# A change to a kernel

A Trainium2 kernel in raw Bass. Each change is traced through the code before it is run; then its result is given, and at the end why.

## The inputs

From the reference program:

~~~python
kernel_name = 'mk_flamingo_gated_d4_seqx_r8_9c19eb'
~~~

The reference program's inputs, by name, type and shape:

~~~text
x: float32 [8, 128, 128]
ctx_1024: float32 [8, 77, 128]
fside_Bx16xSxS2_0: float32 [8, 16, 128, 77]
fside_SxS2_0: float32 [128, 77]
mask_BxS2_bf0: bool [8, 77]
mask_BxS2_bk1: bool [8, 77]
g_xattn: float32 [4]
g_ffn: float32 [4]
L0_xattn_Wq: float32 [128, 128]
L0_xattn_bq: float32 [128]
L0_xattn_Wk: float32 [128, 128]
L0_xattn_bk: float32 [128]
L0_xattn_Wv: float32 [128, 128]
L0_xattn_bv: float32 [128]
L0_xattn_Wo: float32 [128, 128]
L0_xattn_bo: float32 [128]
L0_ffn_router_w: float32 [128, 7]
L0_ffn_routing_bias: float32 [7]
L0_ffn_shared_gate: float32 [128, 352]
L0_ffn_shared_up: float32 [128, 352]
L0_ffn_shared_down: float32 [352, 128]
L0_ffn_routed_gate: float32 [7, 128, 352]
L0_ffn_routed_up: float32 [7, 128, 352]
L0_ffn_routed_down: float32 [7, 352, 128]
L1_xattn_Wq: float32 [128, 128]
L1_xattn_bq: float32 [128]
L1_xattn_Wk: float32 [128, 128]
L1_xattn_bk: float32 [128]
L1_xattn_Wv: float32 [128, 128]
L1_xattn_bv: float32 [128]
L1_xattn_Wo: float32 [128, 128]
L1_xattn_bo: float32 [128]
L1_ffn_router_w: float32 [128, 8]
L1_ffn_up_w: float32 [7, 128, 512]
L1_ffn_gate_w: float32 [7, 128, 512]
L1_ffn_down_w: float32 [7, 512, 128]
L1_ffn_shared_up_w: float32 [128, 512]
L1_ffn_shared_gate_w: float32 [128, 512]
L1_ffn_shared_down_w: float32 [512, 128]
L2_xattn_ln_gamma: float32 [128]
L2_xattn_ln_beta: float32 [128]
L2_xattn_w_q: float32 [128, 1024]
L2_xattn_w_kv: float32 [128, 2048]
L2_xattn_w_out: float32 [1024, 128]
L2_xattn_b_out: float32 [128]
L2_xattn_gate: float32 [1]
L2_ffn_router_w: float32 [8, 128]
L2_ffn_gate_w: float32 [8, 128, 256]
L2_ffn_gate_b: float32 [8, 256]
L2_ffn_up_w: float32 [8, 128, 256]
L2_ffn_up_b: float32 [8, 256]
L2_ffn_down_w: float32 [8, 256, 128]
L2_ffn_down_b: float32 [8, 128]
L3_xattn_Wq: float32 [128, 512]
L3_xattn_Wkv: float32 [128, 1024]
L3_xattn_Wo: float32 [512, 128]
L3_xattn_ln_x_g: float32 [128]
L3_xattn_ln_x_b: float32 [128]
L3_xattn_ln_l_g: float32 [128]
L3_xattn_ln_l_b: float32 [128]
L3_xattn_ln_o_g: float32 [128]
L3_xattn_ln_o_b: float32 [128]
L3_ffn_W_router: float32 [128, 8]
L3_ffn_b_router: float32 [8]
L3_ffn_W1: float32 [8, 128, 512]
L3_ffn_b1: float32 [8, 512]
L3_ffn_W2: float32 [8, 512, 128]
L3_ffn_b2: float32 [8, 128]
~~~

## The kernel

This version passes the check below. Parts that the changes do not touch are left out, as marked.

~~~python
from contextlib import ExitStack
import concourse.bass as bass
from concourse import mybir
F32 = mybir.dt.float32
BF16 = mybir.dt.bfloat16
F32R = mybir.dt.float32r
U8 = mybir.dt.uint8
ACT = mybir.ActivationFunctionType
ALU = mybir.AluOpType
AX = mybir.AxisListType
B, S, D, SK = 8, 128, 128, 77
SP = SK + 1
T = B * S
HALF = T // 2
E = 8
# ... lines 16 to 24 left out
(BQ0, BK0, BV0, BO0, BQ1, BK1, BV1, BO1, G2, B2, BO2, XG3, XB3, LG3, LB3, OG3, OB3) = range(17)
# ... lines 26 to 39 left out
GUESS = (-0.035, 1.02)
EVALS = 3
TURNS = EVALS + 1
FILLS = (3, 2, 2)
GROUP = 2
# ... lines 45 to 50 stand in the diff
def build(nc, a, out):
    ctx = ExitStack()
    with ctx:
        def sb(name, shape, dt=F32):
            return ctx.enter_context(nc.sbuf_tensor(name, shape, dt))
# ... lines 56 to 58 left out
        xn = sb("xn", [D, T])
# ... lines 60 to 65 left out
        tg = sb("tg", [128, NROW])
        bad = sb("bad", [1, 1])
        bad_i = sb("bad_i", [1, 1], mybir.dt.int32)
        identr = sb("identr", [128, 128], F32R)
        tiny = sb("tiny", [128, 1])
# ... lines 71 to 76 stand in the diff
        keep = sb("keep", [128, B, SK], U8)
        bias1 = sb("bias1", [128, B, SP])
        mrow = sb("mrow", [1, B, SK], BF16)
        onerow = sb("onerow", [1, 128], BF16)
        wa = [sb(f"wa{i}", [D, n]) for i, n in enumerate((512, 512, 4096, 2048))]
        sq = sb("sq", [128, 2, HALF])
        lnv = sb("lnv", [128, 2, HALF])
        rstd = sb("rstd", [128, 2, HALF])
# ... lines 85 to 87 left out
        sel = sb("sel", [128, E, 128], BF16)
        identb = sb("identb", [128, 128], BF16)
# ... lines 90 to 138 left out
        with ExitStack() as wide:
# ... lines 140 to 147 left out
            ot = sb_wide("ot", [128, 1024])
            kw2 = kw[:, 0:8 * B * SK].rearrange("p (c b s) -> p c b s", c=8, s=SK)
            kw3 = kw[:].rearrange("p (c b s) -> p c b s", c=4, s=KEYS[3])
            vw2 = vw[0:SK, :].rearrange("p (b n) -> p b n", b=B)
# ... lines 152 to 162 left out
        ps = ctx.enter_context(nc.psum_tensor("ps", [128, 8, 512], F32))
# ... lines 164 to 176 left out
        init_v, tanh_s = sem("init_v"), sem("tanh_s")
# ... lines 178 to 182 left out
        x_rdy = sem("x_rdy")
        c_ps, sq_s, var_ps, ln_s, rs_s, xn_s, aff_s = (sem(n) for n in ("c_ps", "sq_s", "var_ps", "ln_s", "rs_s", "xn_s", "aff_s"))
        un_ps, ua_s, uv_s = sem("un_ps"), sem("ua_s"), sem("uv_s")
        s_ps, tm_s, lw_s, e_s, sw_s, rc_s, p_s = (sem(n) for n in ("s_ps", "tm_s", "lw_s", "e_s", "sw_s", "rc_s", "p_s"))
        pt_ps, pt_s, vf_ps, va_s, vv_s, pv_ps, ot_s, out_ps, y_s = (sem(n) for n in (
            "pt_ps", "pt_s", "vf_ps", "va_s", "vv_s", "pv_ps", "ot_s", "out_ps", "y_s"))
# ... lines 189 to 211 left out
        lg_ps, rx_in, rx_s, c3_s, ct_ps, ct_s, cb_ps, cbs_s, gu_ps, g_s, h_s, hd_s, dn_ps, t_sum, pa_s = (sem(n) for n in (
            "lg_ps", "rx_in", "rx_s", "c3_s", "ct_ps", "ct_s", "cb_ps", "cbs_s", "gu_ps", "g_s", "h_s", "hd_s", "dn_ps", "t_sum", "pa_s"))
# ... lines 214 to 217 left out
        LN = []
# ... lines 219 to 222 left out
        def context():
            for i in range(2):
                LN.append((cxf[:, i * CXH:(i + 1) * CXH], cxnf[:, i * CXH:(i + 1) * CXH], CXH, XG3, XB3))
        def ln_pair(src, dst, g=None, b=None):
            at = len(LN)
# ... lines 228 to 242 stand in the diff
        def ln_banks(u):
            return (u % 2, 2 + u % 2)
        def ln_done(eng, u):
            if LN[u][3] is None:
                eng.wait_ge(xn_s, u + 1)
            else:
                eng.wait_ge(aff_s, AFF[u + 1])
        UNIT0 = {2: 0, 3: 19}
        SHADOW = {2: 10, 3: 8}
        GAP = {2: 18, 3: 16}
        AHEAD = {2: 3, 3: 2}
        LATE0 = {2: 0, 3: 10}
        LATE = {2: 2, 3: 1}
        def by_act(l, r):
# ... lines 257 to 262 stand in the diff
            return {2: 0, 3: 5}[l] + b + 1
        def score_at(l, h):
            a, c = h % 2, h // 2
            return (4 * (2 * a + c // 4) + c % 4) if l == 2 else (2 * (2 * a + c // 2) + c % 2)
        def weighed_before(b):
# ... lines 268 to 271 left out
        TABLES = ((rw, "rw"), (fside, "fside"), (pad, "pad"), (keep, "keep"), (sel, "sel"), (identb, "identb"))
# ... lines 273 to 276 left out
        def _(sp):
# ... lines 278 to 298 left out
            for h in range(2):
                sp.wait_ge(x_rdy, 15 + h)
# ... lines 301 to 303 left out
        def _(pe):
            def layernorm_centers(u0, ready=lambda i: None):
                for u in (u0, u0 + 1):
                    src, _, n, _, _ = LN[u]
                    ready(u - u0)
                    pe.matmul(ps[:, ln_banks(u)[0], 0:n], center, src, start=True, stop=True).then_inc(c_ps, 1)
            def center_unit(u):
                src, _, n, _, _ = LN[u]
                pe.matmul(ps[:, ln_banks(u)[0], 0:n], center, src, start=True, stop=True).then_inc(c_ps, 1)
            def spread_unit(u):
                n = LN[u][2]
                pe.wait_ge(sq_s, u + 1)
                pe.matmul(ps[:, ln_banks(u)[1], 0:n], mean, sq[:, u % 2, 0:n], start=True, stop=True).then_inc(var_ps, 1)
            def layernorm_spreads(u0):
                for u in (u0, u0 + 1):
                    n = LN[u][2]
                    pe.wait_ge(sq_s, u + 1)
                    pe.matmul(ps[:, ln_banks(u)[1], 0:n], mean, sq[:, u % 2, 0:n], start=True, stop=True).then_inc(var_ps, 1)
# ... lines 322 to 327 stand in the diff
                elif r == 1:
                    pe.wait_ge(t_sum, 2 * E * l + 2)
                elif r % 2 == 0:
                    pe.wait_ge(ua_s, by_act(l, r))
                else:
                    pe.wait_ge(uv_s, by_dve(l, r))
            def context_unit(l, r):
                unit_free(l, r)
                bank, w = 6 - 2 * (r % 2), wa[l]
                K0, V0 = (1024, 2048) if l == 2 else (512, 1024)
                src, each = (cx, cxf) if l == 2 else (cxn, cxnf)
                for i in range(2):
                    if r < {2: 8, 3: 4}[l]:
                        m = pe.matmul(ps[:, bank + i, 0:CXH], w[:, K0 + r * 128:K0 + r * 128 + 128], each[:, i * CXH:i * CXH + CXH],
                                      start=True, stop=True)
                    elif l == 2:
                        m = pe.matmul(ps[0:SK, bank + i, :], src[:, r - 8, :], w[:, V0 + i * 512:V0 + i * 512 + 512], start=True, stop=True)
                    else:
                        m = pe.matmul(ps[0:SK, bank + i, :], src[:, 2 * (r - 4) + i, :], w[:, V0:V0 + 512], start=True, stop=True)
# ... lines 347 to 353 stand in the diff
                if l == 3 and k >= 2:
                    c0 = 256 * (k - 2)
                for i in range(2):
                    m = pe.matmul(ps[:, bank + i, :], w[:, c0 + i * 128:c0 + i * 128 + 128], xn[:, h * HALF:h * HALF + HALF], start=True, stop=True)
                m.then_inc(un_ps, 1)
            def value_bank(l, b, i, bank):
                if l == 2:
                    return pe.matmul(ps[0:SK, bank, :], cx[:, b, :], wa[2][:, 2048 + i * 512:2048 + i * 512 + 512], start=True, stop=True)
                return pe.matmul(ps[:, bank, :], xn[:, b * S:b * S + S], wa[3][:, 1024:1536], start=True, stop=True)
            def gap_unit(l):
                unit_free(l, GAP[l])
                for i in range(2):
                    m = value_bank(l, 2 if l == 2 else i, i, 6 + i)
                m.then_inc(un_ps, 1)
            def scores(l, b):
                n, nk = B * (l - 2) + b, KEYS[l]
                r = SHADOW[l] + 4 * (b // 4) + 3
# ... lines 371 to 386 left out
            def turn(l, b, k):
# ... lines 388 to 394 left out
                for i in range(4):
                    if l == 2:
                        h, s0, s1 = 4 * k + i, 0, SK
                    else:
                        h, s0, s1 = 4 * (k // 2) + i, *((0, SK) if k % 2 == 0 else (SK, nk))
                    at = score_at(l, h) * nk
                    m = pe.transpose(ps[0:s1 - s0, 4 + k % 2, i * 128:i * 128 + 128], pw[:, b % 3, at + s0:at + s1], ident)
# ... lines 402 to 417 stand in the diff
                    a, c = h % 2, h // 2
# ... lines 419 to 432 stand in the diff
                        o = ps[64 * a:64 * a + 64, 7, c * 128:c * 128 + 128]
                        at = h // 4 * 1024 + h % 4 * 128
                        pe.matmul(o, vc3[:, b, h * d:h * d + d], pt[0:SK, at:at + 128], start=True, stop=False)
                        m = pe.matmul(o, vl3[:, b, h * d:h * d + d], pt[:, at + 512:at + 640], start=False, stop=True)
# ... lines 437 to 449 stand in the diff
                pe.wait_ge(ld_wa[l], 16)
                context_unit(l, 0)
# ... lines 452 to 464 stand in the diff
                token_unit(l, 1, 0)
                scores(l, 0)
                token_unit(l, 1, 1)
                token_unit(l, 1, 2)
# ... lines 469 to 471 left out
                for b in range(B):
# ... lines 473 to 478 left out
                    if l == 2 and late(l, b):
                        late_values(l, b, 0)
                    turn(l, b, 2)
                    turn(l, b, 3)
# ... lines 483 to 488 stand in the diff
                pe.wait_ge(ld_wa[0], 16)
                w = wa[0]
                for h in range(2):
                    pe.matmul(ps[:, 6 + h, 0:CXH], w[:, 128:256], cxf[:, h * CXH:h * CXH + CXH], start=True, stop=True).then_inc(kall_ps, 1)
# ... lines 493 to 496 left out
            def keys_turned():
                pe.wait_ge(kc_s, 1)
                pe.wait_ge(ln_s, 2)
# ... lines 500 to 503 left out
            def sparse_queries():
                for h in range(2):
                    ln_done(pe, LN_A[0] + h)
                    pe.wait_ge(kall_s, h + 1)
                    pe.matmul(ps[:, 6 + h, :], wa[0][:, 0:128], xn[:, h * HALF:h * HALF + HALF], start=True, stop=True).then_inc(qall_ps, 1)
# ... lines 509 to 548 left out
            def final_sums(b):
# ... lines 550 to 554 left out
                for u in range(2):
                    for c in range(4):
                        at = u * 1024 + c * 256
                        m = pe.matmul(ps[32 * c:32 * c + 32, 6, u * 256:u * 256 + 256], ones[0:SK, 0:32], pT[0:SK, b % (2 * GROUP), at:at + 256],
# ... lines 559 to 566 left out
            def flags(g):
                pe.wait_ge(fl_s, GROUP * (g + 1))
                pe.wait_ge(y_s, 1 + max(0, GROUP * g - 2))
# ... lines 570 to 579 left out
            def sparse_project(b):
                pe.wait_ge(o4_s, b + 1)
                pe.wait_ge(wo4_s, 1)
                pe.wait_ge(y_s, 1 + b)
# ... lines 584 to 603 left out
            def free_bank(b, e):
# ... lines 605 to 608 left out
                pe.wait_ge(y_s, 1 + max(0, b - 4 + b % 2))
                return 7
            def attention_sparse():
                keys_turned()
                sparse_queries()
                ln_done(pe, LN_A[0] + 1)
# ... lines 615 to 642 left out
                for u in (LN_C, LN_C + 1):
                    center_unit(u)
                flags(B // GROUP - 1)
                for u in (LN_C, LN_C + 1):
                    spread_unit(u)
# ... lines 648 to 651 left out
                pe.wait_ge(x_rdy, 1)
                pe.wait_ge(xn_s, LN_C + 1)
                center_unit(LN_F[0])
                sparse_project(B - 2)
                spread_unit(LN_F[0])
                sparse_project(B - 1)
                pe.wait_ge(x_rdy, 2)
                pe.wait_ge(xn_s, LN_C + 2)
                center_unit(LN_F[0] + 1)
                spread_unit(LN_F[0] + 1)
# ... lines 662 to 673 stand in the diff
                    pe.wait_ge(k1_s, h + 1)
                    pe.matmul(ps[:, 6 + h, :], wa[1][:, 0:128], xn[:, h * HALF:h * HALF + HALF], start=True, stop=True).then_inc(q1_ps, 1)
            def dense_scores(b, h):
                pe.wait_ge(q1_s, b // 4 + 1)
                pe.wait_ge(km1_s, b + 1)
# ... lines 679 to 715 left out
            def dense_project(b):
                pe.wait_ge(o41_s, b + 1)
                pe.wait_ge(wo1_s, 1)
                pe.wait_ge(y_s, 1 + B + b)
# ... lines 720 to 722 left out
            def attention_dense():
# ... lines 724 to 729 left out
                for b in range(1, B + 1):
# ... lines 731 to 736 left out
                        dense_lower(b, 0)
                    dense_turn(b - 1, 2)
                    dense_turn(b - 1, 3)
                    if b < B:
                        dense_lower(b, 1)
# ... lines 742 to 747 stand in the diff
                    pe.wait_ge(ld_wa[0], 16)
                    attention_sparse()
                    return
                if l == 1:
                    attention_dense()
                    return
                attention_wide(l)
            def experts(l):
                n, H = NC[l], NC[l] * 128
                up, down = H, (2 * H if GATED[l] else H)
                ln_done(pe, LN_F[l])
# ... lines 759 to 761 left out
                def spread(j, b):
                    pe.wait_ge(cbs_s, 4 * j + (2 * E * l + b + 1))
                    j, b = (j + b // 4, b % 4) if isinstance(j, int) else (j, b)
                    e = 2 * j + b // 2
                    w = sel[:, e, :] if isinstance(e, int) else sel[:, bass.ds(e, 1), :].rearrange("p a n -> p (a n)")
# ... lines 767 to 782 left out
                def down_(j, i):
# ... lines 784 to 788 left out
                    if c == 0:
                        pe.wait_ge(t_sum, 4 * j + (2 * E * l + i // n + 1))
# ... lines 791 to 804 left out
                    if k < NU or not last:
                        gate_up(j, k)
                    if i < NU or not last:
                        down_(j, i)
                if l == 0:
# ... lines 810 to 815 stand in the diff
                pe.wait_ge(xl_s, 2 * l + 1)
                for k in range(3):
                    gate_up(0, k)
                step(0, 0)
                pe.wait_ge(c3_s, l + 1)
                c3b = ps[:, 5, :].bitcast(BF16)
                for t in range(B):
                    m = pe.transpose(c3b[0:32, t * 128:t * 128 + 128], c3[:, t, :], identb[:])
# ... lines 824 to 834 left out
            pe.wait_ge(ld_x, 16)
            for l in range(4):
                if l == 0:
                    layernorm_centers(LN_A[0])
# ... lines 839 to 852 stand in the diff
            def layernorm_squares(u0):
                for u in (u0, u0 + 1):
                    n = LN[u][2]
                    act.wait_ge(c_ps, u + 1)
                    act.activation(sq[:, u % 2, 0:n], ps[:, ln_banks(u)[0], 0:n], ACT.Square).then_inc(sq_s, 1)
            def layernorm(u0):
                layernorm_squares(u0)
                layernorm_rest(u0)
            def square_unit(u):
                n = LN[u][2]
                act.wait_ge(c_ps, u + 1)
                act.activation(sq[:, u % 2, 0:n], ps[:, ln_banks(u)[0], 0:n], ACT.Square).then_inc(sq_s, 1)
# ... lines 865 to 880 stand in the diff
                if r < {2: 8, 3: 4}[l]:
                    if l == 2:
                        dst = kw2[:, r, :, :].rearrange("p (i b) s -> p i (b s)", i=2)
                        src = ps[:, bank:bank + 2, 0:CXH]
                    else:
                        dst = kw3[:, r, :, 0:SK].rearrange("p (i b) s -> p i b s", i=2)
                        src = ps[:, bank:bank + 2, 0:CXH].rearrange("p i (b s) -> p i b s", s=SK)
                elif l == 2:
                    dst, src = vw2[:, r - 8, :], ps[0:SK, bank:bank + 2, :]
                else:
                    dst, src = vc3[:, 2 * (r - 4):2 * (r - 4) + 2, :], ps[0:SK, bank:bank + 2, :]
                act.activation(dst, src, ACT.Copy).then_inc(ua_s, 1)
            def token_unit(l, h, k):
                act.wait_ge(un_ps, UNIT0[l] + SHADOW[l] + 4 * h + k + 1)
# ... lines 895 to 897 left out
                else:
                    c = 2 * k if l == 2 else 2 * (k - 2)
                    act.activation(qw[:, c:c + 2, h * HALF:h * HALF + HALF], ps[:, 6:8, :], ACT.Copy, scale=QSCALE[l]).then_inc(ua_s, 1)
            def gap_unit(l):
                act.wait_ge(un_ps, UNIT0[l] + GAP[l] + 1)
                if l == 2:
                    act.activation(vw2[:, 2, :], ps[0:SK, 6:8, :], ACT.Copy).then_inc(ua_s, 1)
                else:
                    act.activation(vl3[:, 0:2, :], ps[:, 6:8, :], ACT.Copy).then_inc(ua_s, 1)
            def late_values(l, b):
                act.wait_ge(vf_ps, LATE0[l] + LATE[l] * b + 1)
                if l == 2:
                    act.activation(vw2[:, b + AHEAD[l], 0:512], ps[0:SK, 7, :], ACT.Copy).then_inc(va_s, 1)
                else:
                    act.activation(vl3[:, b + AHEAD[l], :], ps[:, 6, :], ACT.Copy).then_inc(va_s, 1)
            def exps(l, b):
                n, W_ = B * (l - 2) + b, HEADS[l] * KEYS[l]
                act.wait_ge(lw_s, n + 1)
                act.activation(pw[:, b % 3, 0:W_], pw[:, b % 3, 0:W_], ACT.Exp).then_inc(e_s, 1)
# ... lines 917 to 923 stand in the diff
                if l < 3:
                    act.activation(y[:, b * S:b * S + S], ps[:, 6, 0:128], ACT.Identity, bias=v1(BO2)).then_inc(y_s, 1)
                else:
                    act.activation(y[:, b * S:b * S + S], ps[:, 6, 0:128], ACT.Copy).then_inc(y_s, 1)
            def attention_wide(l):
# ... lines 929 to 939 stand in the diff
                token_unit(l, 1, 0)
                exps(l, 0)
                token_unit(l, 1, 2)
                gap_unit(l)
                exps(l, 1)
                for b in range(B):
# ... lines 946 to 949 left out
                    if l == 2 and late(l, b):
# ... lines 951 to 953 left out
                    if l == 3 and late(l, b):
# ... lines 955 to 958 left out
            def sparse_inputs():
                act.wait_ge(ld_vec, 16)
                for h in range(2):
                    act.wait_ge(kall_ps, h + 1)
                    act.activation(kall[:].rearrange("p b s -> p (b s)")[:, h * CXH:h * CXH + CXH], ps[:, 6 + h, 0:CXH], ACT.Identity,
                                   bias=v1(BK0)).then_inc(kall_s, 1)
            def sparse_guess(h):
                act.wait_ge(r2_s, h + 1)
                half = sd[:, h * HALF:h * HALF + HALF]
                act.activation(half, half, ACT.Ln, scale=8 ** -0.5 / SK, bias=tiny[:, 0:1]).then_inc(gl_s, 1)
                act.wait_ge(gl_s, h + 1)
                act.activation(half, half, ACT.Exp, scale=0.5).then_inc(ge_s, 1)
                act.wait_ge(ge_s, h + 1)
                act.activation(half, half, ACT.Identity, bias=shift[:, 0:1]).then_inc(gd_s, 1)
            def sparse_queries():
                act.wait_ge(kt_ps, 1)
                act.activation(kt[:, 0:4, :], ps[0:SK, 2, :], ACT.Copy).then_inc(kta_s, 1)
                for h in range(2):
                    act.wait_ge(qall_ps, h + 1)
                    act.activation(qall[:, h * HALF:h * HALF + HALF], ps[:, 6 + h, :], ACT.Identity, bias=v1(BQ0)).then_inc(qall_s, 1)
                    act.activation(qb[:, h * HALF:h * HALF + HALF], ps[:, 6 + h, :], ACT.Identity, bias=v1(BQ0)).then_inc(qb_s, 1)
# ... lines 980 to 996 left out
            def shares(b, u, e):
                act.wait_ge(sum_ps[u], EVALS * b + e + 1)
                act.activation(lnc[:, u, :], ps[:, 4 + u, 256:512], ACT.Ln, bias=tiny[:, 0:1]).then_inc(lnc_s[u], 1)
                act.wait_ge(lnc_s[u], EVALS * b + e + 1)
                act.activation(rcp[:, u, :], lnc[:, u, :], ACT.Exp, scale=-1.0).then_inc(rcp_s[u], 1)
            def misfit(b):
                act.wait_ge(fs_ps, b + 1)
                act.wait_ge(fl_s, b)
                act.activation(junk[:], ps[:, 6, :], ACT.Square, bias=minus[:, 0:1], accum_out=fl[:, b:b + 1]).then_inc(fl_s, 1)
            def weighed(b, bank=6):
# ... lines 1007 to 1009 left out
                act.activation(o4[:, b % 2, :], ps[:, bank, :], ACT.Identity, bias=v1(BV0)).then_inc(o4_s, 1)
            def sparse_projected(b):
                act.wait_ge(op_ps, b + 1)
                act.activation(y[:, b * S:b * S + S], ps[:, 7, 0:128], ACT.Identity, bias=v1(BO0)).then_inc(y_s, 1)
            def attention_sparse():
                sparse_queries()
                act.wait_ge(init_g, 12)
                for b in range(B):
                    odd, late = b % 2, b >= 2 * GROUP
                    for e in range(EVALS):
                        rest(b, 0, e)
                        if e == 0 and odd and late:
# ... lines 1022 to 1032 left out
                    if not odd and late:
# ... lines 1034 to 1039 left out
                for u in (LN_C, LN_C + 1):
                    root_unit(u)
# ... lines 1042 to 1044 left out
                square_unit(LN_F[0])
                sparse_projected(B - 2)
                root_unit(LN_F[0])
                sparse_projected(B - 1)
                square_unit(LN_F[0] + 1)
                root_unit(LN_F[0] + 1)
            def dense_inputs():
                for h in range(2):
                    act.wait_ge(k1_ps, h + 1)
                    act.activation(k1[:].rearrange("p b s -> p (b s)")[:, h * CXH:h * CXH + CXH], ps[:, 6 + h, 0:CXH], ACT.Identity,
                                   bias=v1(BK1)).then_inc(k1_s, 1)
                act.wait_ge(tab_s, 2)
                act.activation(bh[:], bias1[:], ACT.Copy).then_inc(bh_s, 1)
            def dense_queries():
                for h in range(2):
                    act.wait_ge(q1_ps, h + 1)
                    act.activation(q1[:, h * HALF:h * HALF + HALF], ps[:, 6 + h, :], ACT.Identity, bias=v1(BQ1)).then_inc(q1_s, 1)
            def dense_exp(b, h):
# ... lines 1063 to 1065 left out
                act.activation(p1[:, b % 2, 8 * h:8 * h + 8, :].rearrange("p (u h) s -> p u (h s)", u=2), ps[:, 2 * h:2 * h + 2, 0:4 * SP],
                               ACT.Exp).then_inc(e1_s, 1)
# ... lines 1068 to 1072 left out
            def dense_weighed(b):
# ... lines 1074 to 1076 left out
                act.activation(o41[:], ps[:, 6, :], ACT.Identity, bias=v1(BV1)).then_inc(o41_s, 1)
            def dense_projected(b):
                act.wait_ge(op1_ps, b + 1)
                act.activation(y[:, b * S:b * S + S], ps[:, 7, 0:128], ACT.Identity, bias=v1(BO1)).then_inc(y_s, 1)
# ... lines 1081 to 1105 left out
            def experts(l):
                n = NC[l]
                for h in range(2):
                    hs = slice(h * HALF, h * HALF + HALF)
                    ln_done(act, LN_F[l] + h)
                    act.activation(xh[:, hs], xn[:, hs], ACT.Copy).then_inc(xh_s, 1)
                act.wait_ge(rx_in, l + 1)
                act.activation(rt[:, 1], rt[:, 0], ACT.Exp, scale=-1.0 if l == 0 else 1.0).then_inc(rx_s, 1)
# ... lines 1114 to 1116 left out
                def gate(j, i):
# ... lines 1118 to 1130 left out
                    if isinstance(j, int):
                        bias = v1(j * (2 * n) + c0)
                    else:
                        settled(act)
                        bias = vec[:, bass.ds(j * (2 * n) + c0, 1)]
                    if GATED[l]:
                        act.activation(gs[:, i % 2, :], ps[:, i % 2, :], ACT.Silu, bias=bias).then_inc(g_s, 1)
                    else:
                        act.activation(hb[:, i % 4, :], ps[:, i % 2, :], ACT.Relu, bias=bias).then_inc(h_s, 1)
# ... lines 1140 to 1146 left out
                def shares(j, b):
                    act.wait_ge(cb_ps, 4 * j + (2 * E * l + b + 1))
                    act.wait_ge(t_sum, 4 * j + (2 * E * l + b + 1))
                    act.activation(cbs[:, b % 2, :], ps[:, 6 + b % 2, :], ACT.Copy).then_inc(cbs_s, 1)
# ... lines 1151 to 1159 left out
                    step(0, i)
                with act.Fori(0, E // 2 - 1) as j:
                    for i in range(2, NU + 2):
                        step(j, i)
                for i in range(2, NU + 2):
# ... lines 1165 to 1171 stand in the diff
                    layernorm_squares(LN_A[0])
                    sparse_inputs()
                    layernorm_rest(LN_A[0])
                elif l == 1:
                    layernorm_squares(LN_A[1])
                    dense_inputs()
                    layernorm_rest(LN_A[1])
                attention(l)
                if l == 3:
                    layernorm(LN_Y)
                if l:
                    layernorm(LN_F[l])
                experts(l)
        @block.gpsimd
        def _(g):
# ... lines 1187 to 1189 left out
            g.sem_inc(cbs_s, 2)
            g.sem_inc(t_sum, 2)
            g.sem_inc(pa_s, 2)
            g.sem_inc(y_s, 1)
# ... lines 1194 to 1273 left out
            def gather(l, b, h):
                g.wait_ge(t_sum, b + (2 * E * l + 3))
                xs = x[:, h * HALF:h * HALF + HALF]
                g.tensor_tensor(xs, xs, tt[:, h, :], ALU.add).then_inc(pa_s, 1)
            def split_layer(l):
                g.wait_ge(y_s, B * (l + 1) + 1)
# ... lines 1280 to 1318 left out
        def _(v):
            steps = [0]
            class Steps:
# ... lines 1322 to 1329 left out
                def within(self, at, turn=0, per=0):
                    def step(ins, k=[0]):
                        k[0] += 1
                        ins.then_inc(dch, 1)
                        v.wait_ge(dch, self.turn * self.per + (steps[0] + at + k[0]) + turn * per)
# ... lines 1335 to 1340 left out
            def ln_unit(u):
                _, dst, n, g, b = LN[u]
                v.wait_ge(rs_s, u + 1)
                v.tensor_tensor(dst, ps[:, ln_banks(u)[0], 0:n], rstd[:, u % 2, 0:n], ALU.mult).then_inc(xn_s, 1)
# ... lines 1345 to 1347 left out
            def layernorm(u0):
                ln_unit(u0)
                ln_unit(u0 + 1)
            def context_unit(l, r):
                v.wait_ge(un_ps, UNIT0[l] + r + 1)
                bank = 4
                if r < {2: 8, 3: 4}[l]:
                    if l == 2:
                        dst = kw2[:, r, :, :].rearrange("p (i b) s -> p i (b s)", i=2)
                        src = ps[:, bank:bank + 2, 0:CXH]
                    else:
                        dst = kw3[:, r, :, 0:SK].rearrange("p (i b) s -> p i b s", i=2)
                        src = ps[:, bank:bank + 2, 0:CXH].rearrange("p i (b s) -> p i b s", s=SK)
                elif l == 2:
                    dst, src = vw2[:, r - 8, :].rearrange("p (i n) -> p i n", i=2), ps[0:SK, bank:bank + 2, :]
                else:
                    dst, src = vc3[:, 2 * (r - 4):2 * (r - 4) + 2, :], ps[0:SK, bank:bank + 2, :]
                v.tensor_copy(dst, src).then_inc(uv_s, 1)
            def token_unit(l, h, k):
                v.wait_ge(un_ps, UNIT0[l] + SHADOW[l] + 4 * h + k + 1)
# ... lines 1368 to 1373 left out
            def wide_lower(l, b):
# ... lines 1375 to 1378 left out
                top = col[:, b % 3, 0, 0:h].rearrange("p (u h) -> p u h", u=4)
                v.wait_ge(s_ps, n + 1)
                v.tensor_reduce(top, S4, AX.X, ALU.max).then_inc(tm_s, 1)
# ... lines 1382 to 1384 left out
                v.tensor_tensor(P4, S4, top.unsqueeze(3).to_broadcast(view), ALU.subtract).then_inc(lw_s, 1)
            def wide_sums(l, b):
                n, h, nk = B * (l - 2) + b, HEADS[l], KEYS[l]
                v.wait_ge(e_s, n + 1)
                if b >= 3:
                    v.wait_ge(p_s, n - 2)
                v.tensor_reduce(col[:, b % 3, 1, 0:h], pw[:, b % 3, 0:h * nk].rearrange("p (h s) -> p h s", s=nk), AX.X, ALU.add).then_inc(sw_s, 1)
                v.wait_ge(sw_s, n + 1)
# ... lines 1393 to 1414 stand in the diff
                wide_lower(l, 0)
                token_unit(l, 1, 1)
                wide_sums(l, 0)
                wide_lower(l, 1)
                token_unit(l, 1, 3)
                for b in range(B):
# ... lines 1421 to 1424 left out
                    if l == 2 and late(l, b):
# ... lines 1426 to 1470 left out
            def again(slot, at):
                P = pT[0:SK, slot, :]
                n = [at]
# ... lines 1474 to 1516 left out
                assert n[0] == at + AGAIN, n[0] - at
# ... lines 1518 to 1532 left out
            def attention_sparse():
# ... lines 1534 to 1547 left out
                layernorm(LN_C)
                ln_unit(LN_F[0])
                residual(0, 1)
                ln_unit(LN_F[0] + 1)
# ... lines 1552 to 1600 left out
            def route(l, between):
                step = Steps()
                n = E - 1 if l == 0 else E
                L, X, Pb, oh1, oh2, w1, w2, val = (rt[:, i, :, 0:n] for i in range(8))
                res = rt[:, 9]
                m1, m2, s1, s2, r1 = (rc[:, i, :] for i in range(5))
                bc = [128, B, n]
# ... lines 1608 to 1615 stand in the diff
                    step(v.tensor_tensor(oh, rv, spread(s2), ALU.is_equal))
                v.wait_ge(lg_ps, l + 1)
                logits = ps[:, 7, 0:B * E].rearrange("p (t e) -> p t e", e=E)
                if l in (0, 3):
                    rb = row[:, (RB0 if l == 0 else RB3):][:, 0:E].unsqueeze(1).to_broadcast([128, B, E])
                    step(v.tensor_tensor(rt[:, 0], logits, rb, ALU.add))
                    if l == 0:
                        v.sem_inc(rx_in, 1)
                        between(0)
                        v.wait_ge(rx_s, 1)
                        step(v.tensor_scalar(w1, X, 1.0, None, ALU.add))
                        step(v.reciprocal(val, w1))
                    else:
# ... lines 1629 to 1642 stand in the diff
                if l:
                    v.wait_ge(rx_s, l + 1)
                if l == 1:
                    step(v.tensor_reduce(s1, X, AX.X, ALU.add))
                    step(v.reciprocal(r1, s1))
                    step(v.scalar_tensor_tensor(out=res, in0=oh1, scalar=2.0, in1=spread(r1), op0=ALU.mult, op1=ALU.mult))
# ... lines 1649 to 1652 left out
                src = val if l == 0 else X
# ... lines 1654 to 1659 left out
                step(v.tensor_tensor(w1, src, oh2, ALU.mult))
# ... lines 1661 to 1678 left out
            def experts(l):
                n = NC[l]
                NU = 4 * n
                def low_x(h):
                    hs = slice(h * HALF, h * HALF + HALF)
                    v.wait_ge(xh_s, 2 * l + h + 1)
                    v.tensor_tensor(xl[:, hs], xn[:, hs], xh[:, hs].bitcast(F32), ALU.subtract).then_inc(xl_s, 1)
# ... lines 1686 to 1718 left out
                def combine(j, b):
                    v.wait_ge(dn_ps, j * NU + (U0[l] + b * n + n + 4))
                    v.wait_ge(cbs_s, 4 * j + (2 * E * l + b + 3))
                    v.wait_ge(pa_s, 4 * j + (2 * (E - 1) * l + b + 1))
                    h = b % 2
                    if l < 2:
                        v.tensor_tensor(tt[:, h, :], ps[:, 4 + h, :], cbs[:, h, :], ALU.mult).then_inc(t_sum, 1)
                    else:
# ... lines 1727 to 1730 left out
                        v.scalar_tensor_tensor(out=tt[:, h, :], in0=ps[:, 4 + h, :], scalar=db, in1=cbs[:, h, :],
                                               op0=ALU.add, op1=ALU.mult).then_inc(t_sum, 1)
                def update(h):
                    v.wait_ge(t_sum, 2 * E * l + 2 * E + h + 1)
                    v.wait_ge(pa_s, 2 * (E - 1) * (l + 1) + h + 1)
                    xs = x[:, h * HALF:h * HALF + HALF]
                    v.tensor_tensor(xs, xs, tt[:, h, :], ALU.add).then_inc(x_rdy, 1)
# ... lines 1738 to 1763 left out
            def residual(l, h):
                if l < 3:
                    v.wait_ge(y_s, B * l + (h + 1) * B // 2 + 1)
                else:
                    ln_done(v, LN_Y + h)
                xs, ys = x[:, h * HALF:h * HALF + HALF], y[:, h * HALF:h * HALF + HALF]
                v.scalar_tensor_tensor(out=xs, in0=ys, scalar=tg[:, GX + l:GX + l + 1], in1=xs,
                                       op0=ALU.mult, op1=ALU.add).then_inc(x_rdy, 1)
# ... lines 1772 to 1782 stand in the diff
            v.wait_ge(tanh_s, 1)
            v.tensor_tensor(tg[:, GX + 2:GX + 3], tg[:, GX + 2:GX + 3], tg[:, GATE2:GATE2 + 1], ALU.mult).then_inc(tg_s, 1)
            v.wait_ge(tg_s, 1)
            for l in range(4):
                if l == 0:
# ... lines 1788 to 1790 left out
                if l < 2:
                    layernorm(LN_A[l])
                attention(l)
                if l:
                    for h in range(2):
                        if l == 3:
                            ln_unit(LN_Y + h)
                        residual(l, h)
                    layernorm(LN_F[l])
                experts(l)
def kernel(**inputs):
# ... lines 1802 to 1820 left out
    sel = np.zeros((128, E, 128), ml_dtypes.bfloat16)
    for e in range(E):
        sel[[e, E + e, 2 * E + e], e] = 1
    identb = np.eye(128).astype(ml_dtypes.bfloat16)
# ... lines 1825 to 1855 left out
    w2 = expert_w([i["L2_ffn_gate_w"], i["L2_ffn_up_w"]], i["L2_ffn_down_w"])
    w3 = expert_w([i["L3_ffn_W1"]], i["L3_ffn_W2"])
    arrays = {
        "x": i["x"].transpose(2, 0, 1).reshape(D, T), "cx": i["ctx_1024"].transpose(2, 0, 1), "sel": sel, "identb": identb, "const": const, "vec": vec, "row": row,
# ... lines 1860 to 1862 left out
        "wa0": wa0, "wa1": wa1, "wa2": wa2, "wa3": wa3, "w0": w0, "w1": w1, "w2": w2, "w3": w3,
# ... lines 1864 to 1874 left out
~~~

## The check

Each version is built for the chip and then run in the instruction-level simulator with its race detector on. The run must end, and the outputs must be finite and agree with the reference within bounds. A version can fail by a data race, a semaphore race, a deadlock, NaN or inf, wrong values, a read of memory that it has not written, or a refusal by the build. The simulator fills memory that was never written with NaN and refuses most reads of bytes that still belong to an earlier tile.

## Change 1, to the kernel above

~~~diff
--- before.py
+++ after.py
@@ -45,6 +45,7 @@
 TURN = 19
 AGAIN = 4 + LONG * TURN + 5
 TINY = 2.0 ** -60
+EPS = 1e-5
 MOST = (64.0, 64.0, 64.0)
 CSPLIT, CWHOLE, CSTEP, CWIDE = 4, 1, 2, 2
 HIGH = ("dve", "pe", "act", "pe")
@@ -71,6 +72,7 @@
         minus = sb("minus", [128, 1])
         shift = sb("shift", [128, 1])
         eps = sb("eps", [128, 1])
+        eps2 = sb("eps2", [128, 1])
         rw = sb("rw", [D, 4, E])
         fside = sb("fside", [S, SK])
         pad = sb("pad", [128, B, SK], U8)
@@ -228,15 +230,14 @@
             for i in range(2):
                 LN.append((src[:, i * HALF:(i + 1) * HALF], dst[:, i * HALF:(i + 1) * HALF], HALF, g, b))
             return at
-        LN_A, LN_A2, LN_F, LN_Y = [], {}, [], None
+        LN_A, LN_F, LN_Y, TWICE = [], [], None, set()
         for l in range(4):
-            LN_A.append(ln_pair(x, xn))
+            LN_A.append(ln_pair(x, xn, *{2: (G2, B2), 3: (LG3, LB3)}.get(l, ())))
+            if l >= 2:
+                TWICE |= {LN_A[l], LN_A[l] + 1}
             if l == 0:
                 context()
-            if l == 2:
-                LN_A2[l] = ln_pair(xn, xn, G2, B2)
             if l == 3:
-                LN_A2[l] = ln_pair(xn, xn, LG3, LB3)
                 LN_Y = ln_pair(y, y, OG3, OB3)
             LN_F.append(ln_pair(x, xn))
         AFF = [sum(1 for u in LN[:i] if u[3] is not None) for i in range(len(LN) + 1)]
@@ -257,6 +258,8 @@
             return UNIT0[l] // 2 + UNIT0[l] % 2 + r // 2
         def by_dve(l, r):
             return UNIT0[l] // 2 + r // 2
+        def parts_of(l, b):
+            return 2 * b if l == 2 else 2 * B + b
         def late(l, b):
             return b + AHEAD[l] < B
         def late_rows(l, b):
@@ -322,6 +325,17 @@
             def layernorm(u0, ready=lambda i: None):
                 layernorm_centers(u0, ready)
                 layernorm_spreads(u0)
+            def stay_warm(n):
+                for i in range(n):
+                    pe.matmul(ps[:, 4, 0:256], identb[:], sel[:, 0:2, :].rearrange("p a n -> p (a n)"), start=True, stop=True)
+            def last_norm(u0, ahead, behind, ready):
+                for u in (u0, u0 + 1):
+                    stay_warm(ahead[u - u0])
+                    ready(u - u0)
+                    center_unit(u)
+                spread_unit(u0)
+                spread_unit(u0 + 1)
+                stay_warm(behind)
             def unit_free(l, r):
                 if r == 0:
                     pe.wait_ge(cbs_s, 2 * E * l + 2)
@@ -347,7 +361,7 @@
                 m.then_inc(un_ps, 1)
             def token_unit(l, h, k):
                 r = SHADOW[l] + 4 * h + k
-                ln_done(pe, LN_A2[l] + h)
+                ln_done(pe, LN_A[l] + h)
                 unit_free(l, r)
                 bank, w = 6 - 2 * (r % 2), wa[l]
                 c0 = 256 * k if l == 2 or k >= 2 else 512 + 256 * k
@@ -402,16 +416,18 @@
                 m.then_inc(pt_ps, 1)
             def late_values(l, b, i):
                 n = B * (l - 2) + b
-                if l == 2 and i == 0:
-                    pe.wait_ge(ot_s, n)
+                if l == 2:
+                    pe.wait_ge(ot_s, parts_of(l, b))
+                    if i:
+                        pe.wait_ge(va_s, late_rows(l, b))
                 else:
                     pe.wait_ge(y_s, 2 * B + 1 + n)
                 if b == 0:
                     pe.wait_ge(ua_s, by_act(l, GAP[l]) + 1)
-                value_bank(l, b + AHEAD[l], i, 7 if l == 2 and i == 0 else 6).then_inc(vf_ps, 1)
+                value_bank(l, b + AHEAD[l], i, 7 if l == 2 else 6).then_inc(vf_ps, 1)
             def weigh(l, b):
                 n, d = B * (l - 2) + b, 64
-                pe.wait_ge(ot_s, n)
+                pe.wait_ge(ot_s, parts_of(l, b))
                 if b == 0:
                     pe.wait_ge(ua_s, by_act(l, GAP[l]) + 1)
                 for h in range(HEADS[l]):
@@ -419,14 +435,14 @@
                     if l == 2:
                         if h % 4 == 0:
                             pe.wait_ge(pt_s, 4 * n + h // 4 + 1)
-                        if h == 0 and late(l, b):
-                            pe.wait_ge(va_s, late_rows(l, b))
-                        if h == 8:
+                        if h == 0:
                             pe.wait_ge(y_s, 2 * B + 1 + n)
-                            if late(l, b):
-                                pe.wait_ge(vv_s, late_rows(l, b))
-                        o = ps[64 * a:64 * a + 64, 7 if h < 8 else 6, c % 4 * 128:c % 4 * 128 + 128]
+                        if h == 8 and late(l, b):
+                            pe.wait_ge(vv_s, late_rows(l, b))
+                        o = ps[64 * a:64 * a + 64, 6 + h // 8, c % 4 * 128:c % 4 * 128 + 128]
                         m = pe.matmul(o, vw2[:, b, h * d:h * d + d], pt[0:SK, h * 128:h * 128 + 128], start=True, stop=True)
+                        if h == 7:
+                            m.then_inc(pv_ps, 1)
                     else:
                         if h % 4 == 0:
                             pe.wait_ge(pt_s, 4 * n + h // 2 + 2)
@@ -437,13 +453,14 @@
                 m.then_inc(pv_ps, 1)
             def project(l, b):
                 n, w = B * (l - 2) + b, wa[l]
-                pe.wait_ge(ot_s, n + 1)
+                pe.wait_ge(ot_s, parts_of(l, b) + 1)
                 if l == 3 and late(l, b):
                     pe.wait_ge(va_s, late_rows(l, b))
                 C, O0 = {2: (8, 3072), 3: (4, 1536)}[l]
                 for c in range(C):
-                    at = c * 128 if l == 3 else (c // 4 ^ 1) * 512 + c % 4 * 128
-                    m = pe.matmul(ps[:, 6, 0:128], w[:, O0 + c * 128:O0 + c * 128 + 128], ot[:, at:at + 128],
+                    if c == 4:
+                        pe.wait_ge(ot_s, parts_of(l, b) + 2)
+                    m = pe.matmul(ps[:, 6, 0:128], w[:, O0 + c * 128:O0 + c * 128 + 128], ot[:, c * 128:c * 128 + 128],
                                   start=(c == 0), stop=(c == C - 1))
                 m.then_inc(out_ps, 1)
             def attention_wide(l):
@@ -452,13 +469,7 @@
                 layernorm_centers(LN_A[l], lambda i: pe.wait_ge(x_rdy, 4 * l - 1 + i))
                 context_unit(l, 1)
                 layernorm_spreads(LN_A[l])
-                context_unit(l, 2)
-                context_unit(l, 3)
-                layernorm_centers(LN_A2[l], lambda i: ln_done(pe, LN_A[l] + i))
-                context_unit(l, 4)
-                context_unit(l, 5)
-                layernorm_spreads(LN_A2[l])
-                for r in range(6, SHADOW[l]):
+                for r in range(2, SHADOW[l]):
                     context_unit(l, r)
                 for k in range(4):
                     token_unit(l, 0, k)
@@ -483,6 +494,7 @@
                     if late(l, b):
                         late_values(l, b, LATE[l] - 1)
                     weigh(l, b)
+                stay_warm(7)
                 project(l, B - 1)
             def sparse_inputs():
                 pe.wait_ge(ld_cx, 16)
@@ -662,12 +674,17 @@
             def dense_inputs():
                 pe.wait_ge(ld_wa[1], 16)
                 w = wa[1]
+                pe.wait_ge(cbs_s, 2 * E + 2)
                 for h in range(2):
                     pe.matmul(ps[:, 6 + h, 0:CXH], w[:, 128:256], cxf[:, h * CXH:h * CXH + CXH], start=True, stop=True).then_inc(k1_ps, 1)
+                pe.wait_ge(t_sum, 2 * E + 2)
                 for b in range(B):
                     m = pe.matmul(ps[0:SK, 4 + b // 4, b % 4 * 128:b % 4 * 128 + 128], cx[:, b, :], w[:, 256:384], start=True, stop=True)
                     if b % 4 == 3:
                         m.then_inc(v1_ps, 1)
+                    if b % 4 == 1:
+                        pe.wait_ge(x_rdy, 3 + b // 4)
+                        center_unit(LN_A[1] + b // 4)
             def dense_queries():
                 for h in range(2):
                     ln_done(pe, LN_A[1] + h)
@@ -742,6 +759,7 @@
                     if b >= 2:
                         dense_project(b - 2)
                     dense_values(b - 1)
+                stay_warm(6)
                 dense_project(B - 1)
             def attention(l):
                 if l == 0:
@@ -810,6 +828,8 @@
                     pe.wait_ge(ld_t, 16 * len(TABLES))
                 for t in range(B):
                     if t == B // 2:
+                        if l:
+                            stay_warm(2)
                         ln_done(pe, LN_F[l] + 1)
                     m = pe.matmul(ps[:, 7, t * E:t * E + E], xn[:, t * S:t * S + S], rw[:, l, :], start=True, stop=True)
                 m.then_inc(lg_ps, 1)
@@ -839,14 +859,13 @@
                     sparse_inputs()
                     layernorm_spreads(LN_A[0])
                 elif l == 1:
-                    layernorm_centers(LN_A[1], lambda i: pe.wait_ge(x_rdy, 3 + i))
                     dense_inputs()
                     layernorm_spreads(LN_A[1])
                 attention(l)
                 if l == 3:
-                    layernorm(LN_Y, lambda i: pe.wait_ge(y_s, B * 3 + (i + 1) * B // 2 + 1))
+                    last_norm(LN_Y, (0, 4), 0, lambda i: pe.wait_ge(y_s, B * 3 + (i + 1) * B // 2 + 1))
                 if l:
-                    layernorm(LN_F[l], lambda i: pe.wait_ge(x_rdy, 4 * l + 1 + i))
+                    last_norm(LN_F[l], (20, 3) if l == 3 else (0, 5), 10, lambda i: pe.wait_ge(x_rdy, 4 * l + 1 + i))
                 experts(l)
         @block.scalar
         def _(act):
@@ -865,16 +884,13 @@
             def root_unit(u):
                 n = LN[u][2]
                 act.wait_ge(var_ps, u + 1)
-                act.activation(lnv[:, u % 2, 0:n], ps[:, ln_banks(u)[1], 0:n], ACT.Ln, bias=eps[:, 0:1]).then_inc(ln_s, 1)
+                scale, bias = (1.0 + EPS, eps2) if u in TWICE else (1.0, eps)
+                act.activation(lnv[:, u % 2, 0:n], ps[:, ln_banks(u)[1], 0:n], ACT.Ln, scale=scale, bias=bias[:, 0:1]).then_inc(ln_s, 1)
                 act.wait_ge(ln_s, u + 1)
                 act.activation(rstd[:, u % 2, 0:n], lnv[:, u % 2, 0:n], ACT.Exp, scale=-0.5).then_inc(rs_s, 1)
             def layernorm_rest(u0):
-                for u in (u0, u0 + 1):
-                    n = LN[u][2]
-                    act.wait_ge(var_ps, u + 1)
-                    act.activation(lnv[:, u % 2, 0:n], ps[:, ln_banks(u)[1], 0:n], ACT.Ln, bias=eps[:, 0:1]).then_inc(ln_s, 1)
-                    act.wait_ge(ln_s, u + 1)
-                    act.activation(rstd[:, u % 2, 0:n], lnv[:, u % 2, 0:n], ACT.Exp, scale=-0.5).then_inc(rs_s, 1)
+                root_unit(u0)
+                root_unit(u0 + 1)
             def context_unit(l, r):
                 act.wait_ge(un_ps, UNIT0[l] + r + 1)
                 bank = 6
@@ -917,7 +933,7 @@
             def turned(l, b, k):
                 n, rows = B * (l - 2) + b, (S if l == 3 and k % 2 else SK)
                 act.wait_ge(pt_ps, 4 * n + k + 1)
-                act.wait_ge(pv_ps, n)
+                act.wait_ge(pv_ps, parts_of(l, b))
                 act.activation(pt[0:rows, k * 512:k * 512 + 512], ps[0:rows, 4 + k % 2, :], ACT.Copy).then_inc(pt_s, 1)
             def projected(l, b):
                 act.wait_ge(out_ps, B * (l - 2) + b + 1)
@@ -929,11 +945,7 @@
                 layernorm_squares(LN_A[l])
                 context_unit(l, 0)
                 layernorm_rest(LN_A[l])
-                context_unit(l, 2)
-                layernorm_squares(LN_A2[l])
-                context_unit(l, 4)
-                layernorm_rest(LN_A2[l])
-                for r in range(6, SHADOW[l], 2):
+                for r in range(2, SHADOW[l], 2):
                     context_unit(l, r)
                 token_unit(l, 0, 0)
                 token_unit(l, 0, 2)
@@ -1165,7 +1177,7 @@
                     step(E // 2 - 1, i, True)
             act.wait_ge(ld_row, 16)
             act.activation(tg[:], row[:], ACT.Tanh).then_inc(tanh_s, 1)
-            act.wait_ge(init_v, 7)
+            act.wait_ge(init_v, 8)
             for l in range(4):
                 act.preload_act_table_set(LN_EXP)
                 if l == 0:
@@ -1393,22 +1405,17 @@
                 v.reciprocal(col[:, b % 3, 2, 0:h], col[:, b % 3, 1, 0:h]).then_inc(rc_s, 1)
             def late_values(l, b):
                 v.wait_ge(vf_ps, LATE0[l] + LATE[l] * b + 2)
-                v.tensor_copy(vw2[:, b + AHEAD[l], 512:1024], ps[0:SK, 6, :]).then_inc(vv_s, 1)
+                v.tensor_copy(vw2[:, b + AHEAD[l], 512:1024], ps[0:SK, 7, :]).then_inc(vv_s, 1)
             def weighed(l, b):
                 n = B * (l - 2) + b
-                v.wait_ge(pv_ps, n + 1)
                 v.wait_ge(out_ps, n)
-                if l == 2:
-                    v.tensor_copy(ot[:].rearrange("p (i c) -> p i c", i=2), ps[:, 6:8, :]).then_inc(ot_s, 1)
-                else:
-                    v.tensor_copy(ot[:, 0:512], ps[:, 7, :]).then_inc(ot_s, 1)
+                for i in range(2 if l == 2 else 1):
+                    v.wait_ge(pv_ps, parts_of(l, b) + i + 1)
+                    v.tensor_copy(ot[:, i * 512:i * 512 + 512], ps[:, 6 + i if l == 2 else 7, :]).then_inc(ot_s, 1)
             def attention_wide(l):
                 context_unit(l, 1)
                 layernorm(LN_A[l])
-                context_unit(l, 3)
-                context_unit(l, 5)
-                layernorm(LN_A2[l])
-                for r in range(7, SHADOW[l], 2):
+                for r in range(3, SHADOW[l], 2):
                     context_unit(l, r)
                 token_unit(l, 0, 1)
                 token_unit(l, 0, 3)
@@ -1608,8 +1615,9 @@
                 rv = rev[:, 0:n].unsqueeze(1).to_broadcast(bc)
                 def spread(c):
                     return c.unsqueeze(2).to_broadcast(bc)
-                def first_max(values, m, oh):
+                def top(values, m):
                     step(v.reduce_max(m, values, AX.X))
+                def first(values, m, oh):
                     step(v.tensor_tensor(oh, values, spread(m), ALU.is_equal))
                     step(v.tensor_tensor(oh, oh, rv, ALU.mult))
                     step(v.reduce_max(s2, oh, AX.X))
@@ -1629,14 +1637,17 @@
                         step(v.tensor_copy(val, L))
                 else:
                     step(v.tensor_copy(val, logits))
-                first_max(val, m1, oh1)
+                top(val, m1)
                 if l:
                     step(v.tensor_tensor(L, val, spread(m1), ALU.subtract))
                     v.sem_inc(rx_in, 1)
+                first(val, m1, oh1)
+                if l:
                     between(0)
                 if l != 1:
                     step(v.scalar_tensor_tensor(out=w2, in0=oh1, scalar=NEG, in1=val, op0=ALU.mult, op1=ALU.add))
-                    first_max(w2, m2, oh2)
+                    top(w2, m2)
+                    first(w2, m2, oh2)
                     if l != 2:
                         between(1)
                     step(v.tensor_tensor(oh2, oh1, oh2, ALU.add))
@@ -1772,11 +1783,12 @@
             v.memset(c3[:], 0.0).then_inc(init_v, 1)
             v.memset(cT3[:], 0.0).then_inc(init_v, 1)
             v.memset(onerow[:], 1.0).then_inc(init_v, 1)
-            v.memset(eps[:], 1e-5).then_inc(init_v, 1)
+            v.memset(eps[:], EPS).then_inc(init_v, 1)
+            v.memset(eps2[:], EPS ** 2).then_inc(init_v, 1)
             v.memset(tiny[:], TINY).then_inc(init_v, 1)
             v.memset(minus[:], -1.0).then_inc(init_v, 1)
             v.memset(shift[:], GUESS[0] / GUESS[1]).then_inc(init_v, 1)
-            v.wait_ge(init_v, 7)
+            v.wait_ge(init_v, 8)
             v.wait_ge(ld_c, 16)
             v.tensor_copy(identr[:], ident).then_inc(ir_s, 1)
             same_heads()
~~~

### Trace

1. The diff, hunk by hunk.
- `EPS`, new `eps2` [128,1].
- Norm table: `LN_A2` removed, `LN_A[2]` and `LN_A[3]` get affine rows, `TWICE` is set.
- `parts_of` is added.
- PE `stay_warm` writes bank 4; `last_norm` is added.
- `token_unit` waits on `LN_A`.
- `late_values`, `weigh`, `project`: banks 6/7, `ot_s`, `pv_ps`, `va_s`, `vv_s`, `y_s`, and the `ot` order.
- `attention_wide` loses the second norm on PE, ACT and DVE.
- `dense_inputs`: `cbs_s` and `t_sum` waits, with centers inside the loop.
- `stay_warm` in dense, wide and router.
- `root_unit` gets scale and bias; `turned` and `weighed` get new counts.
- Route is split into `top` and `first`; `init_v` goes 7 to 8.

2. Norm algebra. The first norm gives c/sqrt(v+e), whose variance is v/(v+e). The second divides by sqrt(v/(v+e)+e). The product is c/sqrt(v + e(v+e)) = c/sqrt(v(1+e)+e²). The code computes `Ln` with `scale=1.0+EPS` and bias `EPS ** 2`, then `Exp` with scale -0.5. The formulas match, and the second mean was zero already. ACTIVATE computes func(scale*in+bias), as the Trainium skill's "ScalarE: Activation LUTs" states.

3. Unit numbers: A0 0,1; context 2,3; F0 4,5; A1 6,7; F1 8,9; A2 10,11; F2 12,13; A3 14,15; Y 16,17; F3 18,19. `TWICE` = {10,11,14,15}. `AFF` is rebuilt from `LN`, and `ln_done` takes the `aff_s` branch for 10 and 11. Every pair starts even, so banks 0/1 and 2/3 stay.

4. `eps2`: DVE memset with `init_v`. The increments are c3, cT3, onerow, eps, eps2, tiny, minus, shift = 8. ACT waits for 8 before the layer loop, so `eps2` is written before unit 10.

5. Wide prologue. PE: context 0, centers, context 1, spreads, then 2 up to SHADOW. ACT: squares, context 0, rest, 2, 4... DVE: context 1, layernorm, 3, 5... PE context 2 waits for ACT context 0, ahead of ACT's rest. PE context 5 waits for DVE context 3, behind layernorm, which needs `rs_s`, which needs `var_ps`, already issued. No cycle. Unit totals of `ua_s` and `uv_s` are unchanged. Scores enter banks 0-3 only after `ln_done` on both halves through `token_unit(l, 1, 0)`.

6. `stay_warm`: moving bf16 `sel[:, 0:2, :]` is 256 columns, stationary `identb` 128x128, output 1 KiB of bank 4: legal. Both tables are loaded whole, and `kernel` builds them over 128 rows. The `ld_t` wait sits in the experts code of PE; the first `stay_warm` runs in layer 1, later than `experts(0)`. Does another engine still read bank 4?
- Wide tail: for l = 2 `weigh` waited `pt_s` up to 4n+4, for l = 3 also 4n+4, so ACT has finished banks 4 and 5.
- `last_norm` follows that point on PE.
- Router: down matmuls into bank 4 come later on PE.
- Dense tail: it follows `dense_values(B-1)`, whose waits are left out, so that use cannot be fully settled; the weighed product consumes all turned blocks.

7. Counts of `weigh` for l=2. b=0: `ot_s` >= 0, `y_s` >= 17, heads 0-7 into bank 6, `pv_ps` 1, heads 8-15 into bank 7, `pv_ps` 2. DVE copies bank 6 at `pv_ps` 1 and bank 7 at 2, giving `ot_s` 1, 2. b=3: needs `ot_s` 6; increments 7, 8. b=7: 14, then 15, 16. For l=3, `parts_of` = 16+b, one increment each. `turned` waits `pv_ps` >= 2b, which is all of batch b-1, before it overwrites `pt`.

8. Bank 7 now carries both late halves. Can the second land while ACT reads the first? For i=1 PE waits `va_s` at `late_rows(l, b)`, the same threshold the old `weigh` used for this batch's ACT copy. DVE then copies bank 7 after the second `vf_ps`, and head 8 waits `vv_s` before writing bank 7. For i=0, `ot_s` >= 2b says DVE finished both banks of b-1. At b=0 the `ua_s` wait covers the gap unit's read of banks 6 and 7. The order closes. Batches 5-7 use rows made three batches before, whose `va_s` and `vv_s` waits PE has passed.

9. Could the added `va_s` wait deadlock? ACT's `late_values` needs only the first `vf_ps`, already issued. DVE's needs the second, which now needs ACT's. A cycle needs ACT, before its late copy, to wait on work behind PE's new wait, directly or through another engine, for example on DVE work behind DVE's late copy. The surrounding loop lines are left out. The old `weigh` already waited `va_s` right after this matmul; the printed lines show no such cycle.

10. `project`. Heads h<8 give c=h//2 in 0..3, bank 6, `ot[0:512]`; h>=8 go to 512..1023 in c order. The old XOR undid the old swap, and its removal matches. PE writes bank 6 after `ot_s` 2b+1 while DVE copies bank 7: different banks. At c=4 it waits 2b+2. Bank 6 is rewritten by batch b+1 only after `y_s` 2B+1+n. DVE overwrites `ot` only after `out_ps` >= n.

11. `dense_inputs`. `cbs_s` 18 is the initial 2 plus 16 copies: ACT is done with banks 6/7. `t_sum` 18 means DVE is done with banks 4/5 and the last gates have been consumed. Centers wait `x_rdy` 3 and 4 (residual 1,2; update 3,4). ACT squares both units before the k1 copies; PE does not wait for those copies until later. `c_ps` order is kept.

12. `last_norm`. LN_Y: center 16 at `y_s` 29, four warm matmuls, center 17 at 33, then spreads. Squares arrive independently. LN_F[3] waits `x_rdy` 13, 14, which follow the DVE reads of LN_Y's banks.

13. Route. `L` is rt 0, written and waited by `step` before `rx_in`. `first` writes only oh1 and s2 and reads `val` (rt 7), while ACT reads rt 0 and writes rt 1. Disjoint. `between(0)` supplies `xl_s` from `xh_s`, which ACT raises before its `rx_in` wait. Arithmetic is unchanged.

14. Weighing. No certain fault appears. The riskiest new access is the second late value matmul into bank 7; `pe.wait_ge(va_s, late_rows(l, b))` closes it. Residual doubt lies in the left-out loop order and the dense tail. The forecast is a pass.

Verdict before the run: it passes the check (chance of passing: 85 in 100).

### Result

The version passed the check.

## Why change 1 passed

A near version failed with a data race:

~~~text
PsumBankConflict: PSUM bank conflict (core 0): PE WRITE(ps) and the earlier DVE READ(ps) both use PSUM bank 6, partitions 0-31, and nothing orders them: the earlier instruction is DVE instruction #607 and engine PE is only synchronized with DVE instructions through #606.
Prior Instruction I-9896 : DVE TensorCopy wait:S[pv_ps]>=2 out=[dt.float32@ot_set:[[1024, 128], [1, 512]]] in=[dt.float32@ps_set+3072:[[4096, 128], [1, 512]]]  update:S[ot_s]++1
[cut]
~~~

From that version to this one (the hunks that bear on the fault; 2 others are left out):

~~~diff
--- before.py
+++ after.py
@@ -434,11 +436,9 @@
                         if h % 4 == 0:
                             pe.wait_ge(pt_s, 4 * n + h // 4 + 1)
-                        if h == 0 and late(l, b):
-                            pe.wait_ge(va_s, late_rows(l, b))
-                        if h == 8:
+                        if h == 0:
                             pe.wait_ge(y_s, 2 * B + 1 + n)
-                            if late(l, b):
-                                pe.wait_ge(vv_s, late_rows(l, b))
-                        o = ps[64 * a:64 * a + 64, 7 if h < 8 else 6, c % 4 * 128:c % 4 * 128 + 128]
+                        if h == 8 and late(l, b):
+                            pe.wait_ge(vv_s, late_rows(l, b))
+                        o = ps[64 * a:64 * a + 64, 6 + h // 8, c % 4 * 128:c % 4 * 128 + 128]
                         m = pe.matmul(o, vw2[:, b, h * d:h * d + d], pt[0:SK, h * 128:h * 128 + 128], start=True, stop=True)
                         if h == 7:
@@ -461,6 +461,5 @@
                     if c == 4:
                         pe.wait_ge(ot_s, parts_of(l, b) + 2)
-                    at = c * 128 if l == 3 else (c // 4 ^ 1) * 512 + c % 4 * 128
-                    m = pe.matmul(ps[:, 6, 0:128], w[:, O0 + c * 128:O0 + c * 128 + 128], ot[:, at:at + 128],
+                    m = pe.matmul(ps[:, 6, 0:128], w[:, O0 + c * 128:O0 + c * 128 + 128], ot[:, c * 128:c * 128 + 128],
                                   start=(c == 0), stop=(c == C - 1))
                 m.then_inc(out_ps, 1)
@@ -1413,6 +1412,5 @@
                 for i in range(2 if l == 2 else 1):
                     v.wait_ge(pv_ps, parts_of(l, b) + i + 1)
-                    at = 512 if l == 2 and i == 0 else 0
-                    v.tensor_copy(ot[:, at:at + 512], ps[:, 7 - i, :]).then_inc(ot_s, 1)
+                    v.tensor_copy(ot[:, i * 512:i * 512 + 512], ps[:, 6 + i if l == 2 else 7, :]).then_inc(ot_s, 1)
             def attention_wide(l):
                 context_unit(l, 1)
~~~

The tightest place is layer 2's `project`, which now starts after only half of `ot` is copied. It waits `ot_s` for `parts_of(l, b) + 1` and writes bank 6, while DVE's second copy may still be running. In this version heads 0-7 go to bank 6 through `6 + h // 8`, and `weighed` copies `6 + i`. The first count therefore says bank 6 has been read. The copy still running reads bank 7, and `c == 4` waits for its half of `ot`.

The near version wrote heads 0-7 to bank 7 and copied `7 - i`, so the second copy read bank 6. The message shows that copy: `wait:S[pv_ps]>=2`, source offset 3072, and 3072/512 = bank 6. PE was synchronized only through #606, likely the first copy. The PE instruction is cut from the message; it is likely `project`'s first matmul for batch 0.

The old kernel had the same bank order, but one `tensor_copy` of `ps[:, 6:8, :]` and one `ot_s` count covered both banks. The Trainium skill's "PSUM — Partial Sum Buffer" gives the deciding rule: two engines on one bank and quadrant at once collide. The message applies it.

On a chip. No chip run of this version is shown, and a pass in the simulator leaves that open.

The trace in hindsight. The forecast was right. Step 10 decided it: project writes bank 6 after `ot_s` 2b+1 while DVE copies bank 7. Step 7's counts, `pv_ps` 1 and 2 giving `ot_s` 1 and 2, support it and agree with the message's `pv_ps` wait. Step 14 named the late value matmul into bank 7 as the riskiest access, while the near run broke at the access of step 10. Step 9 left the loop order open and step 6 left `dense_values` open; both rested on left-out lines, and the pass shows neither a deadlock nor a bank 4 conflict in the simulator. Step 13 also took the body of `between(0)` from unprinted lines.

To carry over. When one PSUM evacuation over two banks is split into two counted copies and a consumer starts on the first count, check that the bank the consumer writes is the one the first copy read, not the second.
